# Regrouping the gate computation into one chunk plus three, with the chunk-1 layernorm work, transposes and bias terms rescheduled around it

A Trainium2 kernel in raw Bass, reviewed for correctness before it was run.

## The reference

~~~python
import numpy as np
import jax
import jax.numpy as jnp
def _softmax(x, axis=-1):
    return jax.nn.softmax(x, axis=axis)
def _gelu(x):
    return jax.nn.gelu(x, approximate=True)
def _silu(x):
    return jax.nn.silu(x)
def _sigmoid(x):
    return jax.nn.sigmoid(x)
def _layernorm(x, axis=-1, eps=1e-05):
    m = jnp.mean(x, axis=axis, keepdims=True)
    v = jnp.var(x, axis=axis, keepdims=True)
    return (x - m) / jnp.sqrt(v + eps)
def _scatter_add(tgt, idx, src, axis=0):
    return tgt.at[idx].add(src)
def _segment_sum(src, seg, n):
    return jax.ops.segment_sum(src, seg, n)
kernel_name = 'mk_seq_preln_d1_jaxref_r8_a54337'
def setup_inputs(seed: int=0):
    np.random.seed(seed)
    _w = jnp.asarray
    def _L0_attn_setup():
        import jax, jax.numpy as jnp
        import numpy as np
        DEPTH = 2
        DIM = 128
        SDIM = 32
        B = 32
        S = 64
        EPS = 1e-05
        def _run_selective_scan(x, Wd, bd, Wi, bi, A_log, Wo, bo):
            delta = jax.nn.softplus(jnp.einsum('bsd,dn->bsn', x, Wd) + bd)
            u = jnp.einsum('bsd,dn->bsn', x, Wi) + bi
            decay = jnp.exp(-delta * jax.nn.softplus(A_log))
            drive = delta * u
            def step(h, t):
                d, g = t
                h = d * h + g
                return (h, h)
            h0 = jnp.zeros((x.shape[0], Wd.shape[1]), x.dtype)
            final, hs = jax.lax.scan(step, h0, (decay.swapaxes(0, 1), drive.swapaxes(0, 1)))
            hs = hs.swapaxes(0, 1)
            y = jnp.einsum('bsn,nd->bsd', hs, Wo) + bo
            return (y, final)
        def _reference_tuple_inner(shot_embeddings, Wd, bd, Wi, bi, A_log, Wo, bo, Ws, bs, gamma, beta):
            hidden = shot_embeddings
            class_state = None
            for l in range(Wd.shape[0]):
                hidden, state = _run_selective_scan(hidden, Wd[l], bd[l], Wi[l], bi[l], A_log[l], Wo[l], bo[l])
                class_state = jnp.einsum('bn,nd->bd', state, Ws[l]) + bs[l]
                hidden = hidden + class_state[:, None, :]
            pooled = class_state + hidden.mean(axis=1)
            mu = pooled.mean(axis=-1, keepdims=True)
            var = pooled.var(axis=-1, keepdims=True)
            class_repr = (pooled - mu) / jnp.sqrt(var + EPS) * gamma + beta
            return (class_repr, hidden)
        key = jax.random.key(seed)
        ks = jax.random.split(key, 10)
        sc = 0.02
        return {'shot_embeddings': jax.random.normal(ks[0], (B, S, DIM), jnp.float32), 'Wd': jax.random.normal(ks[1], (DEPTH, DIM, SDIM), jnp.float32) * sc, 'bd': jnp.zeros((DEPTH, SDIM), jnp.float32), 'Wi': jax.random.normal(ks[2], (DEPTH, DIM, SDIM), jnp.float32) * sc, 'bi': jnp.zeros((DEPTH, SDIM), jnp.float32), 'A_log': jax.random.normal(ks[3], (DEPTH, SDIM), jnp.float32), 'Wo': jax.random.normal(ks[4], (DEPTH, SDIM, DIM), jnp.float32) * sc, 'bo': jnp.zeros((DEPTH, DIM), jnp.float32), 'Ws': jax.random.normal(ks[5], (DEPTH, SDIM, DIM), jnp.float32) * sc, 'bs': jnp.zeros((DEPTH, DIM), jnp.float32), 'gamma': jnp.ones((DIM,), jnp.float32), 'beta': jnp.zeros((DIM,), jnp.float32)}
    _L0_attn_in = _L0_attn_setup()
    def _L0_ffn_setup():
        import jax, jax.numpy as jnp
        import numpy as np
        B, S, D, O, E, K = (2, 256, 128, 128, 8, 2)
        key = jax.random.key(seed)
        ks = jax.random.split(key, 6)
        def w(k, shape, fan_in):
            return jax.random.normal(k, shape, jnp.float32) * fan_in ** (-0.5)
        return {'x': jax.random.normal(ks[0], (B, S, D), jnp.float32), 'gate_w': w(ks[1], (E, D), D), 'gate_b': jnp.zeros((E,), jnp.float32), 'w1': w(ks[2], (E, D, O), D), 'b1': jnp.zeros((E, O), jnp.float32), 'w2': w(ks[3], (E, O, O), O), 'b2': jnp.zeros((E, O), jnp.float32), 'w3': w(ks[4], (E, O, O), O), 'b3': jnp.zeros((E, O), jnp.float32)}
    _L0_ffn_in = _L0_ffn_setup()
    _d = {'L0_attn_shot_embeddings': _L0_attn_in['shot_embeddings'], 'L0_attn_Wd': _L0_attn_in['Wd'], 'L0_attn_bd': _L0_attn_in['bd'], 'L0_attn_Wi': _L0_attn_in['Wi'], 'L0_attn_bi': _L0_attn_in['bi'], 'L0_attn_A_log': _L0_attn_in['A_log'], 'L0_attn_Wo': _L0_attn_in['Wo'], 'L0_attn_bo': _L0_attn_in['bo'], 'L0_attn_Ws': _L0_attn_in['Ws'], 'L0_attn_bs': _L0_attn_in['bs'], 'L0_attn_gamma': _L0_attn_in['gamma'], 'L0_attn_beta': _L0_attn_in['beta'], 'L0_ffn_gate_w': _L0_ffn_in['gate_w'], 'L0_ffn_gate_b': _L0_ffn_in['gate_b'], 'L0_ffn_w1': _L0_ffn_in['w1'], 'L0_ffn_b1': _L0_ffn_in['b1'], 'L0_ffn_w2': _L0_ffn_in['w2'], 'L0_ffn_b2': _L0_ffn_in['b2'], 'L0_ffn_w3': _L0_ffn_in['w3'], 'L0_ffn_b3': _L0_ffn_in['b3']}
    _x0 = _d['L0_attn_shot_embeddings']
    _d['L0_attn_shot_embeddings'] = jax.random.normal(jax.random.fold_in(jax.random.key(seed), 1), (4, 512, 128), dtype=_x0.dtype)
    del _x0
    return _d
def reference(L0_attn_shot_embeddings, L0_attn_Wd, L0_attn_bd, L0_attn_Wi, L0_attn_bi, L0_attn_A_log, L0_attn_Wo, L0_attn_bo, L0_attn_Ws, L0_attn_bs, L0_attn_gamma, L0_attn_beta, L0_ffn_gate_w, L0_ffn_gate_b, L0_ffn_w1, L0_ffn_b1, L0_ffn_w2, L0_ffn_b2, L0_ffn_w3, L0_ffn_b3):
    def _L0_attn_ref(shot_embeddings, Wd, bd, Wi, bi, A_log, Wo, bo, Ws, bs, gamma, beta):
        import jax, jax.numpy as jnp
        import numpy as np
        DEPTH = 2
        DIM = 128
        SDIM = 32
        B = 32
        S = 64
        EPS = 1e-05
        def _run_selective_scan(x, Wd, bd, Wi, bi, A_log, Wo, bo):
            delta = jax.nn.softplus(jnp.einsum('bsd,dn->bsn', x, Wd) + bd)
            u = jnp.einsum('bsd,dn->bsn', x, Wi) + bi
            decay = jnp.exp(-delta * jax.nn.softplus(A_log))
            drive = delta * u
            def step(h, t):
                d, g = t
                h = d * h + g
                return (h, h)
            h0 = jnp.zeros((x.shape[0], Wd.shape[1]), x.dtype)
            final, hs = jax.lax.scan(step, h0, (decay.swapaxes(0, 1), drive.swapaxes(0, 1)))
            hs = hs.swapaxes(0, 1)
            y = jnp.einsum('bsn,nd->bsd', hs, Wo) + bo
            return (y, final)
        def _reference_tuple_inner(shot_embeddings, Wd, bd, Wi, bi, A_log, Wo, bo, Ws, bs, gamma, beta):
            hidden = shot_embeddings
            class_state = None
            for l in range(Wd.shape[0]):
                hidden, state = _run_selective_scan(hidden, Wd[l], bd[l], Wi[l], bi[l], A_log[l], Wo[l], bo[l])
                class_state = jnp.einsum('bn,nd->bd', state, Ws[l]) + bs[l]
                hidden = hidden + class_state[:, None, :]
            pooled = class_state + hidden.mean(axis=1)
            mu = pooled.mean(axis=-1, keepdims=True)
            var = pooled.var(axis=-1, keepdims=True)
            class_repr = (pooled - mu) / jnp.sqrt(var + EPS) * gamma + beta
            return (class_repr, hidden)
        return _reference_tuple_inner(shot_embeddings, Wd, bd, Wi, bi, A_log, Wo, bo, Ws, bs, gamma, beta)[1]
    def _L0_ffn_ref(x, gate_w, gate_b, w1, b1, w2, b2, w3, b3):
        import jax, jax.numpy as jnp
        import numpy as np
        B, S, D, O, E, K = (2, 256, 128, 128, 8, 2)
        probs = jax.nn.softmax(x @ gate_w.T + gate_b, axis=-1)
        _, topi = jax.lax.top_k(probs, K)
        onehot = jax.nn.one_hot(topi, E, dtype=probs.dtype)
        cw = jnp.einsum('bske,bsk->bse', onehot, probs[..., :K])
        out = jnp.zeros(x.shape[:2] + (O,), x.dtype)
        for e in range(E):
            h = jax.nn.relu(x @ w1[e] + b1[e])
            h = jax.nn.relu(h @ w2[e] + b2[e])
            h = h @ w3[e] + b3[e]
            out = out + cw[..., e:e + 1] * h
        return out
    x = L0_attn_shot_embeddings
    x = x + _L0_attn_ref(_layernorm(x, axis=-1), L0_attn_Wd, L0_attn_bd, L0_attn_Wi, L0_attn_bi, L0_attn_A_log, L0_attn_Wo, L0_attn_bo, L0_attn_Ws, L0_attn_bs, L0_attn_gamma, L0_attn_beta)
    x = x + _L0_ffn_ref(_layernorm(x, axis=-1), L0_ffn_gate_w, L0_ffn_gate_b, L0_ffn_w1, L0_ffn_b1, L0_ffn_w2, L0_ffn_b2, L0_ffn_w3, L0_ffn_b3)
    return x
_drawn_inputs = setup_inputs
def setup_inputs(seed=0):
    import zlib
    import numpy as np
    out = dict(_drawn_inputs(seed))
    spreads = {'L0_attn_bd': (0.0, 2.0),
     'L0_attn_bi': (0.0, 0.1),
     'L0_attn_bo': (0.0, 0.1),
     'L0_attn_bs': (0.0, 0.1),
     'L0_attn_gamma': (1.0, 0.2),
     'L0_attn_beta': (0.0, 0.1),
     'L0_ffn_gate_b': (0.0, 0.1),
     'L0_ffn_b1': (0.0, 0.744),
     'L0_ffn_b2': (0.0, 0.517),
     'L0_ffn_b3': (0.0, 0.353)}
    factors = {'L0_attn_Wd': 30.323}
    for name, (base, spread) in spreads.items():
        noise = np.random.default_rng([zlib.crc32(name.encode()), seed]).standard_normal(out[name].shape)
        drawn = base * np.exp(spread * noise) if base else spread * noise
        out[name] = jnp.asarray(drawn.astype(out[name].dtype))
    for name, factor in factors.items():
        out[name] = (out[name] * factor).astype(out[name].dtype)
    return out
~~~

## The kernel before

This version passed the check below.

Parts that the change does not touch are left out, as marked.

~~~python
from contextlib import ExitStack
import concourse.bass as bass
from concourse import mybir
F32 = mybir.dt.float32
F16 = mybir.dt.float16
ALU = mybir.AluOpType
ACT = mybir.ActivationFunctionType
AX = mybir.AxisListType
P = 128
B, S, D = 4, 512, 128
N = 32
L = 2
E = 8
J = S // P
ITEMS = J * E
EPS = 1e-5
WARM = (9, 0, 8)
AHEAD = 2
LAG2, LAG3 = 2, 4
DEPTH = 4
NORM_ACT, NORM_POOL, NORM_VECTOR = ((0,), (0, 1)), ((3,), (2, 3)), (1, 2)
GSTEPS = 18
CAP = 20.0
FAR = -1e30
R_BO, R_BS, R_BD, R_BI, R_A = 0, L, 2 * L, 3 * L, 4 * L
ROWS_SCAN = 5 * L
R_B1, R_B2, R_GW = ROWS_SCAN, ROWS_SCAN + E, ROWS_SCAN + 2 * E
ROWS_FFN = 3 * E
ROWS = ROWS_SCAN + ROWS_FFN
def program(nc, x_in, Wd, bd, Wi, bi, A_log, Wo, bo, Ws, bs, gate_w, gate_b, w1, b1, w2, b2, w3, b3, out):
    with ExitStack() as ctx:
        def sb(name, shape, dt=F32):
            return ctx.enter_context(nc.sbuf_tensor(name, shape, dt))
        def sem(name):
            return ctx.enter_context(nc.semaphore(name))
        bank = [ctx.enter_context(nc.psum_tensor(f"bank{i}", [P, 512], F32)) for i in range(8)]
        ZD, ZI = bank[0], bank[1]
        Z2H = [bank[0:2], [bank[7], bank[2]]]
        XT = bank[2:6]
        RB = bank[2]
        PROJ = [*bank[3:6], bank[2]]
        IDLE = bank[5]
        MISC = bank[6]
        WCEN, COMP = bank[7], bank[7]
        TR2 = [bank[7], bank[6], bank[6], bank[7]]
        GATE, CWT, B3P = bank[7], bank[7], [bank[6], bank[7], bank[6], bank[7]]
        Z1, Z2, Y = bank[0:2], bank[3:5], [bank[5], bank[2]]
        ident = sb("ident", [P, P])
        centre = sb("centre", [P, P])
        of_batch = sb("of_batch", [P, B])
        of_tile = sb("of_tile", [B * E, B])
        eps = sb("eps", [P, 1])
        first = sb("first", [P, E])
        rows = sb("rows", [ROWS_SCAN, P])
        rows_ffn = sb("rows_ffn", [ROWS_FFN, P])
        cols = sb("cols", [P, ROWS])
        wdi = sb("wdi", [P, L, 2, N])
        wcen = sb("wcen", [P, 2, N])
        wos0 = sb("wos0", [2 * N, D])
        wosT = sb("wosT", [P, 2, B, N])
        wdi1 = sb("wdi1", [P, 2, B, N])
        bobs = sb("bobs", [P, 2, D])
        bsum1 = sb("bsum1", [P, D])
        bsum0 = sb("bsum0", [P, 1])
        comp = sb("comp", [P, 2, 2, P])
        wos1 = sb("wos1", [P, 2, D])
        wo1 = sb("wo1", [P, B, D])
        ws1 = sb("ws1", [P, B, D])
        const2 = sb("const2", [P, 2])
        bias2 = sb("bias2", [P, 2])
        spa = sb("spa", [P, 4, L])
# ... lines 72 to 111 left out
        T = J * B
        lg = sb("lg", [P, T, E])
        dl = sb("dl", [P, T, E])
        m1 = sb("m1", [P, T])
# ... lines 116 to 120 left out
        top2 = sb("top2", [P, T, E])
        ex = sb("ex", [P, T, E])
        den = sb("den", [P, T])
        pr = sb("pr", [P, T, 2])
        cw = sb("cw", [P, T, E])
        cwT = sb("cwT", [B * E, J, P])
        x_here = [sem(f"x_here{b}") for b in range(B)]
        w_here = [sem(f"w_here{i}") for i in range(3)]
# ... lines 129 to 141 left out
        biased, last_done, proj_mm = sem("biased"), sem("last_done"), sem("proj_mm")
        ln_stat, ln_log, ln_rstd, ln_nmr, norm_act, norm_pool, norm_vector, ln_tr, ln_hi, ln_lo = (
            sem(n) for n in ("ln_stat", "ln_log", "ln_rstd", "ln_nmr", "norm_act", "norm_pool", "norm_vector", "ln_tr", "ln_hi", "ln_lo"))
        gate_mm, gate_step, gate_exp, cwT_mm, cwT_done, b3_mm, b3_added = (
            sem(n) for n in ("gate_mm", "gate_step", "gate_exp", "cwT_mm", "cwT_done", "b3_mm", "b3_added"))
        wh_done, wl_done = sem("wh_done"), sem("wl_done")
        dve = sem("dve")
        z1_mm, z2_mm, y_mm = sem("z1_mm"), sem("z2_mm"), sem("y_mm")
        r1_done, h1_done, l1_done, r2_done, h2_done = (
            sem(n) for n in ("r1_done", "h1_done", "l1_done", "r2_done", "h2_done"))
        l2_pool, l2_dve, y_used = sem("l2_pool"), sem("l2_dve"), sem("y_used")
        last_tiles, stored = sem("last_tiles"), sem("stored")
        block = ctx.enter_context(nc.Block())
# ... lines 155 to 173 left out
        def over_items(eng, step, lag):
            for c in range(AHEAD):
                for k in range(E):
                    step(c, k)
            with eng.Fori(AHEAD, J) as c:
                for k in range(E):
                    step(c, k)
            for k in range(lag):
                step(J, k)
        def place(c, k):
            return c * E + k if isinstance(c, int) and c < AHEAD else None
        HALVES = [slice(0, S // 2), slice(S // 2, S)]
        def by_batch(psum):
            return psum[:, :].rearrange("p (b d) -> p b d", b=B)
        @block.sync
        def _(sp):
            for b in range(B):
                sp.dma_start(xt[:, :, b, :], x_in[b].rearrange("(j p) d -> p j d", p=P)).then_inc(x_here[b], 16)
            for r, v in ((R_BD, bd), (R_BI, bi), (R_A, A_log)):
                sp.dma_start(rows[r:r + L, :].rearrange("l (b n) -> l b n", b=B),
                             v.unsqueeze(1).to_broadcast([L, B, N])).then_inc(rows_here, 16)
            for r, v in ((R_BO, bo), (R_BS, bs)):
                sp.dma_start(rows[r:r + L, :], v).then_inc(rows_here, 16)
            for i, w in enumerate((w1, w2, w3)):
                sp.dma_start(wf[:, i, :, :], w.rearrange("e d o -> d e o")).then_inc(w_here[i], 16)
            for c in range(J - 1):
                sp.wait_ge(y_used, (c + 1) * E)
                sp.dma_start(out[:, c * P:(c + 1) * P, :].rearrange("b p d -> p b d"), xt[:, c, :, :]).then_inc(stored, 16)
            for b in range(B):
                if b < B - 1:
                    sp.wait_ge(last_tiles, b + 1)
                else:
                    sp.wait_ge(y_used, ITEMS)
                sp.dma_start(out[b, S - P:S, :], xt[:, J - 1, b, :]).then_inc(stored, 16)
            sp.wait_ge(stored, 16 * (J - 1 + B))
        @block.gpsimd
        def _(pool):
            pool.memset(ident[:, :], 0.0).then_inc(ident_done, 1)
            pool.wait_ge(ident_done, 1)
            pool.affine_select(out=ident[:, :], in_=ident[:, :], compare_op=ALU.not_equal, fill=1.0, base=0,
                               pattern=[[-1, P]], channel_multiplier=1).then_inc(ident_done, 1)
            for w, v in enumerate((Wo, Ws)):
# ... lines 216 to 223 left out
            pool.wait_ge(wos1_here, 32)
            for w, to in enumerate((wo1, ws1)):
                pool.tensor_tensor(to[:, :, :], wos1[:, w, :].unsqueeze(1).to_broadcast([P, B, D]),
                                   of_batch[:, :].unsqueeze(2).to_broadcast([P, B, D]), ALU.mult).then_inc(blocks_done, 1)
            pool.wait_ge(b3_here, 16)
            pool.wait_ge(blocks_done, 2)
            pool.tensor_tensor(b3d[:, :, :], b3r[:, :].unsqueeze(1).to_broadcast([B * E, B, D]),
                               of_tile[:, :].unsqueeze(2).to_broadcast([B * E, B, D]), ALU.mult).then_inc(blocks_done, 1)
            pool.wait_ge(bobs_here, 32)
            pool.tensor_tensor(bsum1[:, :], bobs[:, 0, :], bobs[:, 1, :], ALU.add).then_inc(biased, 1)
# ... lines 234 to 236 left out
            for j in range(J):
                pool.tensor_tensor(xt[:, j, :, :], xt[:, j, :, :], bsum1[:, :].unsqueeze(1).to_broadcast([P, B, D]), ALU.add).then_inc(biased, 1)
            for i in range(3):
                pool.wait_ge(wh_done, i + 1)
                pool.tensor_tensor(wl[:, i, :, :], wf[:, i, :, :], wh[:, i, :, :], ALU.subtract).then_inc(wl_done, 1)
            def normalise(j):
                pool.wait_ge(ln_nmr, j + 1)
                if j >= 2:
                    pool.wait_ge(ln_tr, j - 1)
                for t in NORM_POOL[min(j, 1)]:
                    done = pool.tensor_scalar(xn[:, j % 2, t, :], xt[:, j, t, :], rstd[:, j, t:t + 1], nmr[:, j, t:t + 1],
                                              ALU.mult, ALU.add)
                done.then_inc(norm_pool, 1)
            normalise(0)
            normalise(1)
            def step(c, k):
                item = (c, k)
                if place(c, k) in (3, 5):
                    normalise({3: 2, 5: 3}[place(c, k)])
                if real(item):
                    pool.wait_ge(r1_done, at(item))
# ... lines 258 to 268 left out
        def _(act):
# ... lines 270 to 284 left out
            for l in range(L):
                if l == 0:
                    act.wait_ge(comp_mm, 1)
                    act.wait_ge(masks_done, 1)
                    for b in range(B):
                        blk = slice(b * N, (b + 1) * N)
                        done = act.activation(comp[:, :, :, blk], COMP[:, :].rearrange("p (w k m) -> p w k m", w=2, k=2)[:, :, :, blk],
                                              ACT.Copy, scale=of_batch[:, b:b + 1])
# ... lines 293 to 305 left out
                if l == 0:
                    act.wait_ge(a_done, 1)
                for i, h in enumerate(HALVES):
                    act.wait_ge(z_delta, 2 * l + i + 1)
                    act.activation(decay[:, h], delta[:, h], ACT.Exp, scale=nspa[:, l:l + 1]).then_inc(z_decay, 1)
                for i in ((0, 1), (2,))[l]:
                    act.wait_ge(w_here[i], 16)
                    act.activation(wh[:, i, :, :], wf[:, i, :, :], ACT.Copy).then_inc(wh_done, 1)
            def rstd_of(j):
                act.wait_ge(ln_stat, j + 1)
                act.activation(lnv[:, j, :], mv[:, j, :, 1], ACT.Ln, bias=eps[:, :]).then_inc(ln_log, 1)
                act.wait_ge(ln_log, j + 1)
                act.activation(rstd[:, j, :], lnv[:, j, :], ACT.Exp, scale=-0.5).then_inc(ln_rstd, 1)
            def normalise(j):
                act.wait_ge(ln_nmr, j + 1)
                if j >= 2:
                    act.wait_ge(ln_tr, j - 1)
                for t in NORM_ACT[min(j, 1)]:
                    done = act.activation(xn[:, j % 2, t, :], xt[:, j, t, :], ACT.Identity, bias=nmr[:, j, t:t + 1],
                                          scale=rstd[:, j, t:t + 1])
                done.then_inc(norm_act, 1)
            def high(j):
                act.wait_ge(ln_tr, j + 1)
                act.activation(xh[:, j, :], TR2[j][:, :], ACT.Copy).then_inc(ln_hi, 1)
            def gate_exps(h):
                tiles = slice(h * T // 2, (h + 1) * T // 2)
                act.wait_ge(gate_step, GSTEPS * h + 3)
                act.activation(ex[:, tiles, :], dl[:, tiles, :], ACT.Exp).then_inc(gate_exp, 1)
            rstd_of(0)
            normalise(0)
            high(0)
            rstd_of(1)
            normalise(1)
            meanwhile = {0: [(high, 1)], 1: [(rstd_of, 2)], 2: [(gate_exps, 0)], 3: [(normalise, 2)], 4: [(rstd_of, 3)],
                         5: [(high, 2), (normalise, 3)], 6: [(high, 3)], 9: [(gate_exps, 1)]}
            def step(c, k):
                item = (c, k)
                if real(item):
                    act.wait_ge(z1_mm, at(item))
                    wait(act, l1_done, at(item, 1 - DEPTH))
                    bias = cols[:, R_B1 + k:R_B1 + k + 1]
                    act.activation(r1[:, k % DEPTH, :], Z1[k % 2][:, :], ACT.Relu, bias=bias).then_inc(r1_done, 1)
                    wait(act, z2_mm, at(item, 1 - DEPTH))
                    act.activation(h1[:, k % DEPTH, :], Z1[k % 2][:, :], ACT.Relu, bias=bias).then_inc(h1_done, 1)
                item = back(c, k, LAG2)
                if real(item):
                    e = item[1]
                    act.wait_ge(z2_mm, at(item))
                    wait_l2(act, item, 1 - DEPTH)
                    act.activation(r2[:, e % DEPTH, :], Z2[e % 2][:, :], ACT.Relu, bias=cols[:, R_B2 + e:R_B2 + e + 1]).then_inc(r2_done, 1)
                for work, j in meanwhile.get(place(c, k), []):
                    work(j)
            over_items(act, step, LAG2)
        @block.vector
        def _(v):
            steps = [0]
            def then(done):
                steps[0] += 1
                done.then_inc(dve, 1)
# ... lines 365 to 369 left out
            v.wait_ge(ident_done, 2)
            v.tensor_scalar(centre[:, :], ident[:, :], -1.0 / D, None, ALU.add).then_inc(centre_done, 1)
            v.tensor_reduce(of_batch[:, :], ident[:, :].rearrange("p (b n) -> p b n", b=B), AX.X, ALU.add).then_inc(masks_done, 1)
            v.tensor_reduce(of_tile[:, :], ident[0:B * E, 0:B * E].rearrange("p (t e) -> p t e", t=B), AX.X, ALU.add).then_inc(masks_done, 1)
            for b in range(B):
                v.wait_ge(x_here[b], 16)
# ... lines 376 to 383 left out
            v.wait_ge(var_done, 2)
            v.tensor_tensor(var[:, 2, :, :], var[:, 1, :, :], var[:, 1, :, :], ALU.mult).then_inc(var_done, 1)
            v.wait_ge(var_done, 3)
            v.scalar_tensor_tensor(var[:, 3, :, :], var[:, 2, :, :], D / 4.0, var[:, 0, :, :], ALU.mult, ALU.add).then_inc(var_done, 1)
            v.tensor_copy(wdi1[:, :, :, :], wdi[:, 1, :, :].unsqueeze(2).to_broadcast([P, 2, B, N]))
            v.wait_ge(wosT_mm, 1)
            v.tensor_copy(wosT[:, :, :, :], MISC[:, 64:64 + 2 * N].rearrange("p (w n) -> p w n", w=2).unsqueeze(2).to_broadcast([P, 2, B, N])).then_inc(wosT_done, 1)
            v.wait_ge(rstd1_done, 1)
            v.tensor_copy(rexp[:, :, :, :], rstd1[:, :, :].rearrange("p b j -> p j b").unsqueeze(3).to_broadcast([P, J, B, N])).then_inc(rexp_done, 1)
            for l in range(L):
                if l == 0:
                    v.wait_ge(zd_mm, 1)
                    for i, h in enumerate(HALVES):
                        v.wait_ge(rb_done, i + 1)
                        v.tensor_tensor(zd[:, h], ZD[:, h], rb[:, h], ALU.mult).then_inc(zd_done, 1)
                    v.wait_ge(rowsT_mm, 1)
                    v.tensor_copy(cols[:, 0:ROWS_SCAN], MISC[:, 0:ROWS_SCAN]).then_inc(cols_done, 1)
# ... lines 401 to 411 left out
                if l == 0:
                    v.tensor_scalar(spa[:, 0, :], cols[:, R_A:R_A + L], CAP, None, ALU.min).then_inc(a_low, 1)
                    v.tensor_tensor(bsum0[:, :], cols[:, R_BO:R_BO + 1], cols[:, R_BS:R_BS + 1], ALU.add).then_inc(bsum_done, 1)
                    v.wait_ge(zi_mm, 1)
                    v.tensor_tensor(zi[:, :], ZI[:, :], rb[:, :], ALU.mult).then_inc(zi_done, 1)
                    v.wait_ge(a_act, 2)
                    then(v.tensor_tensor(spa[:, 3, :], cols[:, R_A:R_A + L], spa[:, 2, :], ALU.max))
                    v.tensor_scalar(nspa[:, :], spa[:, 3, :], -1.0, None, ALU.mult).then_inc(a_done, 1)
                    v.wait_ge(comp_mm, 2)
                    v.tensor_tensor(const2[:, :], MISC[:, 128:130], cols[:, R_BD + 1:R_BI + 2:L], ALU.add).then_inc(const_done, 1)
                    v.wait_ge(zi_done, 1)
                def scan(i):
# ... lines 424 to 428 left out
                    v.tensor_tensor_scan(hs[:, l, h], decay[:, h], drive[:, h],
                                         0.0 if i == 0 else hs[:, l, h.start - 1:h.start], ALU.mult, ALU.add).then_inc(scanned, 1)
                for i, h in enumerate(HALVES):
                    v.wait_ge(z_log, 2 * l + i + 1)
# ... lines 433 to 439 left out
                    v.wait_ge(z_delta, 2 * l + i + 1)
                    v.scalar_tensor_tensor(drive[:, h], zs[i][1], bias_i, delta[:, h], ALU.add, ALU.mult).then_inc(z_drive, 1)
                if l == 1:
                    v.wait_ge(ffn_rowsT_mm, 1)
# ... lines 444 to 449 left out
            v.wait_ge(scanned, 2 * L)
            v.tensor_copy(last[:, :], hs[:, 1, S - 1:S].to_broadcast([P, P])).then_inc(last_done, 1)
            v.wait_ge(ffn_cols_done, 1)
            then(v.tensor_copy(gw16[:, 0, :], cols[:, R_GW:R_GW + E]))
            v.tensor_tensor(gw16[:, 1, :], cols[:, R_GW:R_GW + E], gw16[:, 0, :], ALU.subtract)
            def add_proj(j):
                v.wait_ge(biased, j + 2)
                v.wait_ge(proj_mm, j + 1)
                then(v.tensor_tensor(xt[:, j, :, :], xt[:, j, :, :], by_batch(PROJ[j]), ALU.add))
            def low(j):
                v.wait_ge(ln_hi, j + 1)
                v.tensor_tensor(xl[:, j, :], TR2[j][:, :], xh[:, j, :], ALU.subtract).then_inc(ln_lo, 1)
            def weave(big, small):
                small = list(small)
                for work in big:
                    if small:
                        small.pop(0)()
                    work()
                for work in small:
                    work()
            def statistics(j, small=(), between=None):
                def moments(t):
                    done = v.bn_stats(stats2[:, j, t, :], xt[:, j, t, :])
                    if t == B - 1:
                        steps[0] += 1
                        done.then_inc(dve, 1)
                        if between:
                            between()
                        v.wait_ge(dve, steps[0])
                def aggregate(t):
                    done = v.bn_aggr(mv[:, j, t, :], stats2[:, j, t, :])
                    if t == B - 1:
                        done.then_inc(ln_stat, 1)
                weave([lambda t=t, f=f: f(t) for f in (moments, aggregate) for t in range(B)], small)
            def shift(j):
                v.wait_ge(ln_rstd, j + 1)
                v.wait_ge(ln_stat, j + 1)
                v.scalar_tensor_tensor(nmr[:, j, :], mv[:, j, :, 0], -1.0, rstd[:, j, :], ALU.mult, ALU.mult).then_inc(ln_nmr, 1)
            def gate_steps(h, which):
                return [lambda n=n: gate(h, n) for n in which]
            def gate(h, *which):
                tiles = slice(h * T // 2, (h + 1) * T // 2)
                wide = [P, T // 2, E]
                def over_e(t):
                    return t[:, tiles].unsqueeze(2).to_broadcast(wide)
                firsts = first[:, :].unsqueeze(1).to_broadcast(wide)
                for n in which:
                    if n == 0:
                        v.wait_ge(gate_mm, h + 1)
                        done = v.tensor_tensor(lg[:, tiles, :], GATE[:, 0:T // 2 * E].rearrange("p (t e) -> p t e", e=E),
                                               gb[:, :].unsqueeze(1).to_broadcast(wide), ALU.add)
                        done.then_inc(gate_step, 1)
                        continue
                    v.wait_ge(gate_step, GSTEPS * h + n)
                    if n == 1:
                        done = v.tensor_reduce(m1[:, tiles], lg[:, tiles, :], AX.X, ALU.max)
                    elif n == 2:
                        done = v.tensor_tensor(dl[:, tiles, :], lg[:, tiles, :], over_e(m1), ALU.subtract)
                    elif n == 3:
                        done = v.scalar_tensor_tensor(sc[:, tiles, :], dl[:, tiles, :], 0.0, firsts, ALU.is_equal, ALU.mult)
                    elif n in (4, 10):
                        done = v.tensor_reduce(ms[:, tiles], sc[:, tiles, :], AX.X, ALU.max)
                    elif n == 5:
                        done = v.tensor_tensor(top1[:, tiles, :], sc[:, tiles, :], over_e(ms), ALU.is_equal)
                    elif n == 6:
                        done = v.scalar_tensor_tensor(lg[:, tiles, :], top1[:, tiles, :], FAR, dl[:, tiles, :], ALU.mult, ALU.add)
                    elif n == 7:
                        done = v.tensor_reduce(m2[:, tiles], lg[:, tiles, :], AX.X, ALU.max)
                    elif n == 8:
                        done = v.tensor_tensor(eq[:, tiles, :], lg[:, tiles, :], over_e(m2), ALU.is_equal)
                    elif n == 9:
                        done = v.tensor_tensor(sc[:, tiles, :], eq[:, tiles, :], firsts, ALU.mult)
                    elif n == 11:
                        done = v.tensor_tensor(top2[:, tiles, :], sc[:, tiles, :], over_e(ms), ALU.is_equal)
                    elif n == 12:
                        v.wait_ge(gate_exp, h + 1)
                        done = v.tensor_reduce(den[:, tiles], ex[:, tiles, :], AX.X, ALU.add)
                    elif n == 13:
                        done = v.reciprocal(den[:, tiles], den[:, tiles])
                    elif n == 14:
                        done = v.tensor_tensor(pr[:, tiles, :], ex[:, tiles, 0:2], den[:, tiles].unsqueeze(2).to_broadcast([P, T // 2, 2]), ALU.mult)
                    elif n == 15:
                        done = v.tensor_tensor(top1[:, tiles, :], top1[:, tiles, :], pr[:, tiles, 0:1].to_broadcast(wide), ALU.mult)
                    elif n == 16:
                        done = v.tensor_tensor(top2[:, tiles, :], top2[:, tiles, :], pr[:, tiles, 1:2].to_broadcast(wide), ALU.mult)
                    else:
                        done = v.tensor_tensor(cw[:, tiles, :], top1[:, tiles, :], top2[:, tiles, :], ALU.add)
                    done.then_inc(gate_step, 1)
            v.wait_ge(pool_const, 1)
            add_proj(0)
            statistics(0)
            shift(0)
            v.wait_ge(ln_nmr, 1)
            for t in NORM_VECTOR:
                done = v.tensor_scalar(xn[:, 0, t, :], xt[:, 0, t, :], rstd[:, 0, t:t + 1], nmr[:, 0, t:t + 1], ALU.mult, ALU.add)
            done.then_inc(norm_vector, 1)
            add_proj(1)
            statistics(1, between=lambda: low(0))
            shift(1)
            add_proj(2)
            add_proj(3)
            statistics(2, between=lambda: low(1))
            v.wait_ge(gb_here, 16)
            gate(0, 0, 1, 2, 3, 4)
            def cwT_copy(h):
                v.wait_ge(cwT_mm, h + 1)
                v.tensor_copy(cwT[:, 2 * h:2 * h + 2, :], CWT[0:B * E, 256:512].rearrange("p (j q) -> p j q", j=2)).then_inc(cwT_done, 1)
            def add_b3(j):
                v.wait_ge(b3_mm, j + 1)
                if j == 0:
                    v.wait_ge(y_used, 6)
                v.tensor_tensor(xt[:, j, :, :], xt[:, j, :, :], by_batch(B3P[j]), ALU.add).then_inc(b3_added, 1)
            def before_sums(i):
                if i == 0:
                    shift(2)
                    statistics(3, gate_steps(0, range(5, 13)))
                if i == 1:
                    gate(0, *range(13, GSTEPS))
            def after_sums(i):
                if i in (2, 10):
                    cwT_copy(i // 10)
                if i == 2:
                    shift(3)
                if i in (3, 5):
                    low({3: 2, 5: 3}[i])
                if i in (7, 9, 12, 13):
                    add_b3({7: 0, 9: 1, 12: 2, 13: 3}[i])
            def step(c, k):
                i = place(c, k)
                item = (c, k)
                if real(item):
                    q = k % DEPTH
                    v.wait_ge(r2_done, at(item))
                    wait(v, y_mm, at(item, 1 - DEPTH))
                    v.tensor_copy(h2[:, q, :], r2[:, q, :]).then_inc(h2_done, 1)
                    if k % 2 == 1:
                        v.wait_ge(h2_done, at(item))
                        v.tensor_tensor(l2[:, q, :], r2[:, q, :], h2[:, q, :], ALU.subtract).then_inc(l2_dve, 1)
                if i is not None:
                    before_sums(i)
                item = back(c, k, LAG3 - LAG2)
                if real(item):
                    chunk, e = item
                    v.wait_ge(y_mm, at(item))
                    wait(v, y_used, at(item, 0))
                    if i in (2, 10):
                        v.wait_ge(gate_step, GSTEPS * (i // 10 + 1))
                    if i in (8, 10, E * AHEAD - 1):
                        v.wait_ge(b3_added, {8: 1, 10: 2}.get(i, J))
                    def weigh(t):
                        y = xt[:, chunk, t, :]
                        done = v.scalar_tensor_tensor(y, Y[e % 2][:, t * D:(t + 1) * D], cw[:, chunk * B + t, e:e + 1], y, ALU.mult, ALU.add)
                        if t == B - 1:
                            done.then_inc(y_used, 1)
                        elif isinstance(chunk, int) and chunk * E + e == ITEMS - 1:
                            done.then_inc(last_tiles, 1)
                    small = gate_steps(1, range(5 * (i - 6), min(5 * (i - 5), GSTEPS))) if i in (6, 7, 8, 9) else []
                    weave([lambda t=t: weigh(t) for t in range(B)], small)
                if i is not None:
                    after_sums(i)
            over_items(v, step, LAG3 - LAG2)
        @block.tensor
        def _(pe):
            def keep_warm(n):
                for _ in range(n):
                    pe.matmul(IDLE[:, 0:P], ident[:, :], ident[:, :], start=True, stop=True)
            pe.wait_ge(ident_done, 2)
            for b in range(B):
                pe.wait_ge(x_here[b], 16)
                for j in range(J):
                    done = pe.transpose(XT[b][:, j * P:(j + 1) * P], xt[:, j, b, :], ident[:, :])
                done.then_inc(xT_mm, 1)
                if b == 0:
                    pe.wait_ge(wdi_here, 32)
                    pe.wait_ge(centre_done, 1)
                    pe.matmul(WCEN[:, 0:2 * N], centre[:, :], wdi[:, 0, :, :], start=True, stop=True).then_inc(wcen_mm, 1)
            pe.wait_ge(wos_here, 32)
            pe.transpose(MISC[:, 64:64 + 2 * N], wos0[:, :], ident[0:2 * N, 0:2 * N]).then_inc(wosT_mm, 1)
            pe.wait_ge(wcen_done, 1)
            pe.wait_ge(xT_done, B)
            for kind, z, z_mm in ((0, ZD, zd_mm), (1, ZI, zi_mm)):
# ... lines 631 to 633 left out
                if kind == 0:
                    pe.wait_ge(rexp_done, 1)
                    for j in range(J):
                        done = pe.transpose(RB[:, j * P:(j + 1) * P], rexp[:, j, :, :], ident[:, :])
                    done.then_inc(rb_mm, 1)
                    pe.wait_ge(wosT_done, 1)
                    pe.wait_ge(rows_here, 16 * 5)
                    pe.transpose(MISC[:, 0:ROWS_SCAN], rows[:, :], ident[0:ROWS_SCAN, 0:ROWS_SCAN]).then_inc(rowsT_mm, 1)
                    for w in range(2):
                        done = pe.matmul(COMP[:, w * 2 * P:(w + 1) * 2 * P], wosT[:, w, :, :], wdi1[:, :, :, :], start=True, stop=True)
# ... lines 644 to 665 left out
            pe.wait_ge(bias_done, 1)
            pe.transpose(MISC[:, 0:ROWS_FFN], rows_ffn[:, :], ident[0:ROWS_FFN, 0:ROWS_FFN]).then_inc(ffn_rowsT_mm, 1)
            keep_warm(WARM[2])
            pe.wait_ge(blocks_done, 2)
            pe.wait_ge(scanned, 3)
            def proj_hidden(j):
                if j == J // 2:
                    pe.wait_ge(scanned, 4)
                pe.matmul(PROJ[j][:, :], hs[:, 1, j * P:(j + 1) * P], wo1[:, :, :], start=True, stop=False)
            def proj_class(j):
                if j == 0:
                    pe.wait_ge(last_done, 1)
                pe.matmul(PROJ[j][:, :], last[:, :], ws1[:, :, :], start=False, stop=True).then_inc(proj_mm, 1)
            for j in range(J - 1):
                proj_hidden(j)
                proj_class(j)
            def transposes(j):
                pe.wait_ge(norm_act, j + 1)
                pe.wait_ge(norm_pool, j + 1)
                if j == 0:
                    pe.wait_ge(norm_vector, 1)
                if j == 3:
                    pe.wait_ge(cwT_done, 1)
                for t in range(B):
                    done = pe.transpose(TR2[j][:, t * P:(t + 1) * P], xn[:, j % 2, t, :], ident[:, :])
                done.then_inc(ln_tr, 1)
            def gates(h):
                pe.wait_ge(ln_lo, 2 * h + 2)
                if h == 1:
                    pe.wait_ge(gate_step, 1)
                    pe.wait_ge(cwT_done, 1)
                for n in range(T // 2):
                    j, to, tok = 2 * h + n // B, GATE[:, n * E:(n + 1) * E], slice(n % B * P, (n % B + 1) * P)
                    pe.matmul(to, xh[:, j, tok], gw16[:, 0, :], start=True, stop=False)
                    pe.matmul(to, xl[:, j, tok], gw16[:, 0, :], start=False, stop=False)
                    done = pe.matmul(to, xh[:, j, tok], gw16[:, 1, :], start=False, stop=True)
                done.then_inc(gate_mm, 1)
            def weights_transposed(h):
                pe.wait_ge(gate_step, GSTEPS * (h + 1))
                if h == 1:
                    pe.wait_ge(b3_added, 2)
                for n in range(2):
                    j = 2 * h + n
                    done = pe.transpose(CWT[0:B * E, 256 + n * P:256 + (n + 1) * P], cw[:, j * B:(j + 1) * B, :], ident[:, :])
                done.then_inc(cwT_mm, 1)
            def b3_term(j):
                if j == 0:
                    pe.wait_ge(blocks_done, 3)
                    pe.wait_ge(ln_lo, J)
                elif j == 1:
                    pe.wait_ge(gate_step, GSTEPS + 1)
                elif j == 3:
                    pe.wait_ge(cwT_done, 2)
                else:
                    pe.wait_ge(cwT_done, 2)
                    pe.wait_ge(b3_added, 1)
                pe.matmul(B3P[j][:, :], cwT[:, j, :], b3d[:, :, :], start=True, stop=True).then_inc(b3_mm, 1)
            transposes(0)
            proj_hidden(J - 1)
            meanwhile = {0: [(proj_class, 3), (transposes, 1)], 5: [(transposes, 2), (weights_transposed, 0)], 6: [(transposes, 3)], 9: [(gates, 1), (b3_term, 0)],
                          10: [(b3_term, 1)], 13: [(weights_transposed, 1)], 14: [(b3_term, 2)], 15: [(b3_term, 3)]}
            def step(c, k):
                item = (c, k)
                i = place(c, k)
                if real(item):
                    layernormed = c + 1 if i is not None else J
                    if i == 0:
                        pe.wait_ge(wl_done, 1)
                    if k == 0:
                        pe.wait_ge(ln_hi, layernormed)
                    wait(pe, h1_done, at(item, -1))
                    z = Z1[k % 2][:, :]
                    pe.matmul(z, wh[:, 0, k, :], xh[:, c, :], start=True, stop=False)
                    pe.matmul(z, wl[:, 0, k, :], xh[:, c, :], start=False, stop=False)
                    if k == 0:
                        pe.wait_ge(ln_lo, layernormed)
                    pe.matmul(z, wh[:, 0, k, :], xl[:, c, :], start=False, stop=True).then_inc(z1_mm, 1)
                if i == 2:
                    gates(0)
                item = back(c, k, LAG2)
                if real(item):
                    e, q = item[1], item[1] % DEPTH
                    if i == LAG2:
                        pe.wait_ge(wl_done, 2)
                    if i in (LAG2, LAG2 + 1):
                        pe.wait_ge(ln_stat, e + 1)
                    wait(pe, r2_done, at(item, -1))
                    pe.wait_ge(h1_done, at(item))
                    z = Z2[e % 2][:, :]
                    pe.matmul(z, wh[:, 1, e, :], h1[:, q, :], start=True, stop=False)
                    pe.matmul(z, wl[:, 1, e, :], h1[:, q, :], start=False, stop=False)
                    pe.wait_ge(l1_done, at(item))
                    pe.matmul(z, wh[:, 1, e, :], l1[:, q, :], start=False, stop=True).then_inc(z2_mm, 1)
                item = back(c, k, LAG3)
                if real(item):
                    e, q = item[1], item[1] % DEPTH
                    wait(pe, y_used, at(item, -1))
                    if i == LAG3:
                        pe.wait_ge(wl_done, 3)
                    if i in (LAG3, LAG3 + 1):
                        pe.wait_ge(ln_stat, e + 3)
                    pe.wait_ge(h2_done, at(item))
                    for n, (h, w) in enumerate(((h2, wh), (h2, wl), (l2, wh))):
# ... lines 769 to 773 left out
                    done.then_inc(y_mm, 1)
                for work, j in meanwhile.get(i, []):
                    work(j)
            over_items(pe, step, LAG3)
_INS = ["L0_attn_shot_embeddings", "L0_attn_Wd", "L0_attn_bd", "L0_attn_Wi", "L0_attn_bi", "L0_attn_A_log", "L0_attn_Wo",
        "L0_attn_bo", "L0_attn_Ws", "L0_attn_bs", "L0_ffn_gate_w", "L0_ffn_gate_b", "L0_ffn_w1", "L0_ffn_b1", "L0_ffn_w2",
        "L0_ffn_b2", "L0_ffn_w3", "L0_ffn_b3"]
def kernel(**inputs):
# ... lines 782 to 786 left out
    for name in _INS:
        a = _np.ascontiguousarray(inputs[name])
        arrays[f"in_{name}"] = a
        args.append(nc.dram_tensor(f"in_{name}", a.shape, mybir.dt.from_np(a.dtype), kind="ExternalInput").ap())
    args.append(nc.dram_tensor("result", [B, S, D], F32, kind="ExternalOutput").ap())
# ... lines 792 to 795 left out
~~~

## The change

The gate, top-2 selection and softmax for chunk 0 start as soon as chunk 0 is layernormed, instead of waiting for chunks 0 and 1 together. `GROUPS = ((0, 1), (1, J))` splits the token tiles into 4 and 12. The first group's steps are woven into the projection adds and statistics of chunks 2 and 3. Chunk 1's normalise, transposes and high/low split move a little later, and the `CWT` columns and `B3P` banks are rearranged so that the per-chunk b3 terms still fit in banks 6 and 7.

~~~diff
--- before.py
+++ after.py
@@ -18,8 +18,9 @@
 AHEAD = 2
 LAG2, LAG3 = 2, 4
 DEPTH = 4
 NORM_ACT, NORM_POOL, NORM_VECTOR = ((0,), (0, 1)), ((3,), (2, 3)), (1, 2)
+GROUPS = ((0, 1), (1, J))
 GSTEPS = 18
 CAP = 20.0
 FAR = -1e30
 R_BO, R_BS, R_BD, R_BI, R_A = 0, L, 2 * L, 3 * L, 4 * L
@@ -42,9 +43,9 @@
         IDLE = bank[5]
         MISC = bank[6]
         WCEN, COMP = bank[7], bank[7]
         TR2 = [bank[7], bank[6], bank[6], bank[7]]
-        GATE, CWT, B3P = bank[7], bank[7], [bank[6], bank[7], bank[6], bank[7]]
+        GATE, CWT, B3P = bank[7], bank[7], [bank[6], bank[6], bank[7], bank[6]]
         Z1, Z2, Y = bank[0:2], bank[3:5], [bank[5], bank[2]]
         ident = sb("ident", [P, P])
         centre = sb("centre", [P, P])
         of_batch = sb("of_batch", [P, B])
@@ -327,17 +328,16 @@
             def high(j):
                 act.wait_ge(ln_tr, j + 1)
                 act.activation(xh[:, j, :], TR2[j][:, :], ACT.Copy).then_inc(ln_hi, 1)
             def gate_exps(h):
-                tiles = slice(h * T // 2, (h + 1) * T // 2)
+                tiles = slice(B * GROUPS[h][0], B * GROUPS[h][1])
                 act.wait_ge(gate_step, GSTEPS * h + 3)
                 act.activation(ex[:, tiles, :], dl[:, tiles, :], ACT.Exp).then_inc(gate_exp, 1)
             rstd_of(0)
             normalise(0)
             high(0)
             rstd_of(1)
-            normalise(1)
-            meanwhile = {0: [(high, 1)], 1: [(rstd_of, 2)], 2: [(gate_exps, 0)], 3: [(normalise, 2)], 4: [(rstd_of, 3)],
+            meanwhile = {0: [(normalise, 1)], 1: [(gate_exps, 0), (rstd_of, 2)], 2: [(high, 1)], 3: [(normalise, 2)], 4: [(rstd_of, 3)],
                          5: [(high, 2), (normalise, 3)], 6: [(high, 3)], 9: [(gate_exps, 1)]}
             def step(c, k):
                 item = (c, k)
                 if real(item):
@@ -487,17 +487,18 @@
                 v.scalar_tensor_tensor(nmr[:, j, :], mv[:, j, :, 0], -1.0, rstd[:, j, :], ALU.mult, ALU.mult).then_inc(ln_nmr, 1)
             def gate_steps(h, which):
                 return [lambda n=n: gate(h, n) for n in which]
             def gate(h, *which):
-                tiles = slice(h * T // 2, (h + 1) * T // 2)
-                wide = [P, T // 2, E]
+                tiles = slice(B * GROUPS[h][0], B * GROUPS[h][1])
+                count = tiles.stop - tiles.start
+                wide = [P, count, E]
                 def over_e(t):
                     return t[:, tiles].unsqueeze(2).to_broadcast(wide)
                 firsts = first[:, :].unsqueeze(1).to_broadcast(wide)
                 for n in which:
                     if n == 0:
                         v.wait_ge(gate_mm, h + 1)
-                        done = v.tensor_tensor(lg[:, tiles, :], GATE[:, 0:T // 2 * E].rearrange("p (t e) -> p t e", e=E),
+                        done = v.tensor_tensor(lg[:, tiles, :], GATE[:, 0:count * E].rearrange("p (t e) -> p t e", e=E),
                                                gb[:, :].unsqueeze(1).to_broadcast(wide), ALU.add)
                         done.then_inc(gate_step, 1)
                         continue
                     v.wait_ge(gate_step, GSTEPS * h + n)
@@ -526,9 +527,9 @@
                         done = v.tensor_reduce(den[:, tiles], ex[:, tiles, :], AX.X, ALU.add)
                     elif n == 13:
                         done = v.reciprocal(den[:, tiles], den[:, tiles])
                     elif n == 14:
-                        done = v.tensor_tensor(pr[:, tiles, :], ex[:, tiles, 0:2], den[:, tiles].unsqueeze(2).to_broadcast([P, T // 2, 2]), ALU.mult)
+                        done = v.tensor_tensor(pr[:, tiles, :], ex[:, tiles, 0:2], den[:, tiles].unsqueeze(2).to_broadcast([P, count, 2]), ALU.mult)
                     elif n == 15:
                         done = v.tensor_tensor(top1[:, tiles, :], top1[:, tiles, :], pr[:, tiles, 0:1].to_broadcast(wide), ALU.mult)
                     elif n == 16:
                         done = v.tensor_tensor(top2[:, tiles, :], top2[:, tiles, :], pr[:, tiles, 1:2].to_broadcast(wide), ALU.mult)
@@ -545,36 +546,36 @@
             done.then_inc(norm_vector, 1)
             add_proj(1)
             statistics(1, between=lambda: low(0))
             shift(1)
-            add_proj(2)
-            add_proj(3)
-            statistics(2, between=lambda: low(1))
             v.wait_ge(gb_here, 16)
-            gate(0, 0, 1, 2, 3, 4)
+            weave([lambda: add_proj(2), lambda: add_proj(3)], gate_steps(0, range(0, 2)))
+            statistics(2, gate_steps(0, range(2, 10)))
+            gate(0, 10)
             def cwT_copy(h):
                 v.wait_ge(cwT_mm, h + 1)
-                v.tensor_copy(cwT[:, 2 * h:2 * h + 2, :], CWT[0:B * E, 256:512].rearrange("p (j q) -> p j q", j=2)).then_inc(cwT_done, 1)
+                chunks = slice(*GROUPS[h])
+                v.tensor_copy(cwT[:, chunks, :], CWT[0:B * E, chunks.start * P:chunks.stop * P].rearrange("p (j q) -> p j q", q=P)).then_inc(cwT_done, 1)
             def add_b3(j):
                 v.wait_ge(b3_mm, j + 1)
-                if j == 0:
-                    v.wait_ge(y_used, 6)
+                if j < 2:
+                    v.wait_ge(y_used, (6, 10)[j])
                 v.tensor_tensor(xt[:, j, :, :], xt[:, j, :, :], by_batch(B3P[j]), ALU.add).then_inc(b3_added, 1)
             def before_sums(i):
                 if i == 0:
                     shift(2)
-                    statistics(3, gate_steps(0, range(5, 13)))
+                    statistics(3, gate_steps(0, range(11, GSTEPS)))
                 if i == 1:
-                    gate(0, *range(13, GSTEPS))
+                    low(1)
             def after_sums(i):
                 if i in (2, 10):
                     cwT_copy(i // 10)
                 if i == 2:
                     shift(3)
                 if i in (3, 5):
                     low({3: 2, 5: 3}[i])
-                if i in (7, 9, 12, 13):
-                    add_b3({7: 0, 9: 1, 12: 2, 13: 3}[i])
+                if i in (7, 11, 12, 13):
+                    add_b3({7: 0, 11: 1, 12: 2, 13: 3}[i])
             def step(c, k):
                 i = place(c, k)
                 item = (c, k)
                 if real(item):
@@ -593,10 +594,10 @@
                     v.wait_ge(y_mm, at(item))
                     wait(v, y_used, at(item, 0))
                     if i in (2, 10):
                         v.wait_ge(gate_step, GSTEPS * (i // 10 + 1))
-                    if i in (8, 10, E * AHEAD - 1):
-                        v.wait_ge(b3_added, {8: 1, 10: 2}.get(i, J))
+                    if i in (8, 12, E * AHEAD - 1):
+                        v.wait_ge(b3_added, {8: 1, 12: 2}.get(i, J))
                     def weigh(t):
                         y = xt[:, chunk, t, :]
                         done = v.scalar_tensor_tensor(y, Y[e % 2][:, t * D:(t + 1) * D], cw[:, chunk * B + t, e:e + 1], y, ALU.mult, ALU.add)
                         if t == B - 1:
@@ -689,42 +690,37 @@
                 for t in range(B):
                     done = pe.transpose(TR2[j][:, t * P:(t + 1) * P], xn[:, j % 2, t, :], ident[:, :])
                 done.then_inc(ln_tr, 1)
             def gates(h):
-                pe.wait_ge(ln_lo, 2 * h + 2)
+                pe.wait_ge(ln_lo, GROUPS[h][1])
                 if h == 1:
                     pe.wait_ge(gate_step, 1)
                     pe.wait_ge(cwT_done, 1)
-                for n in range(T // 2):
-                    j, to, tok = 2 * h + n // B, GATE[:, n * E:(n + 1) * E], slice(n % B * P, (n % B + 1) * P)
+                for n in range(B * (GROUPS[h][1] - GROUPS[h][0])):
+                    j, to, tok = GROUPS[h][0] + n // B, GATE[:, n * E:(n + 1) * E], slice(n % B * P, (n % B + 1) * P)
                     pe.matmul(to, xh[:, j, tok], gw16[:, 0, :], start=True, stop=False)
                     pe.matmul(to, xl[:, j, tok], gw16[:, 0, :], start=False, stop=False)
                     done = pe.matmul(to, xh[:, j, tok], gw16[:, 1, :], start=False, stop=True)
                 done.then_inc(gate_mm, 1)
             def weights_transposed(h):
                 pe.wait_ge(gate_step, GSTEPS * (h + 1))
-                if h == 1:
-                    pe.wait_ge(b3_added, 2)
-                for n in range(2):
-                    j = 2 * h + n
-                    done = pe.transpose(CWT[0:B * E, 256 + n * P:256 + (n + 1) * P], cw[:, j * B:(j + 1) * B, :], ident[:, :])
+                for j in range(*GROUPS[h]):
+                    done = pe.transpose(CWT[0:B * E, j * P:(j + 1) * P], cw[:, j * B:(j + 1) * B, :], ident[:, :])
                 done.then_inc(cwT_mm, 1)
             def b3_term(j):
                 if j == 0:
                     pe.wait_ge(blocks_done, 3)
                     pe.wait_ge(ln_lo, J)
-                elif j == 1:
-                    pe.wait_ge(gate_step, GSTEPS + 1)
-                elif j == 3:
-                    pe.wait_ge(cwT_done, 2)
+                    pe.wait_ge(cwT_done, 1)
                 else:
                     pe.wait_ge(cwT_done, 2)
-                    pe.wait_ge(b3_added, 1)
+                    pe.wait_ge(b3_added, {1: 1, 2: 1, 3: 2}[j])
                 pe.matmul(B3P[j][:, :], cwT[:, j, :], b3d[:, :, :], start=True, stop=True).then_inc(b3_mm, 1)
             transposes(0)
             proj_hidden(J - 1)
-            meanwhile = {0: [(proj_class, 3), (transposes, 1)], 5: [(transposes, 2), (weights_transposed, 0)], 6: [(transposes, 3)], 9: [(gates, 1), (b3_term, 0)],
-                          10: [(b3_term, 1)], 13: [(weights_transposed, 1)], 14: [(b3_term, 2)], 15: [(b3_term, 3)]}
+            meanwhile = {0: [(proj_class, 3)], 1: [(transposes, 1)], 5: [(transposes, 2), (weights_transposed, 0)],
+                         6: [(transposes, 3)], 9: [(gates, 1), (b3_term, 0)], 13: [(weights_transposed, 1)],
+                         14: [(b3_term, 1), (b3_term, 2)], 15: [(b3_term, 3)]}
             def step(c, k):
                 item = (c, k)
                 i = place(c, k)
                 if real(item):
@@ -739,9 +735,9 @@
                     pe.matmul(z, wl[:, 0, k, :], xh[:, c, :], start=False, stop=False)
                     if k == 0:
                         pe.wait_ge(ln_lo, layernormed)
                     pe.matmul(z, wh[:, 0, k, :], xl[:, c, :], start=False, stop=True).then_inc(z1_mm, 1)
-                if i == 2:
+                if i == 0:
                     gates(0)
                 item = back(c, k, LAG2)
                 if real(item):
                     e, q = item[1], item[1] % DEPTH
~~~

## The check

The check is the build for the chip, then a run in the instruction-level simulator with its race detector on. The run must end, and the outputs must be finite and agree with the reference within bounds. The ways it can end:

A. it passes
B. a data race: two accesses to the same memory (SBUF, PSUM or DRAM) that nothing orders, a PSUM bank conflict among them
C. a semaphore race: a wait that different increments can meet, or an increment or clear that is not ordered with a wait and can change what the wait sees
D. deadlock or hang: instructions wait on each other for ever, whether the build finds the cycle, the simulator stops, or the run times out
E. NaN or inf turns up in an output or on the way
F. wrong values: finite, but they differ from the reference by more than the check allows
G. a read of memory that was never written or still holds another tile's data, or an access out of bounds
H. the build refuses the kernel: no space, an operand or instruction that the hardware rules do not allow, or a check of the builder such as low-precision accumulation
I. the chip stops the program with an error

## The review, before the run

Conventions inferred from use: `at(item)` is index+1 and `at(item, d)` is index+d. `place` gives i = 0..15 for the two unrolled chunks.

**Bank 6, chunk 1 to chunk 2 (least trusted).** `TR2` is `[bank[7], bank[6], bank[6], bank[7]]`, so `transposes(2)` overwrites what `transposes(1)` left. Its readers are `high(1)` on Scalar and `low(1)` on Vector.
- `transposes(2)` waits only for `norm_act` 3 and `norm_pool` 3. Both normalisations wait for `ln_nmr` 3, which `shift(2)` raises.
- Before the change, `low(1)` ran inside `statistics(2, between=...)`. It preceded `ln_stat` 3, then `rstd_of(2)`, `shift(2)`, the normalisations and `transposes(2)`, so the order was implied.
- Now `shift(2)` is in `before_sums(0)` and `low(1)` is in `before_sums(1)`, so that chain no longer covers `low(1)`.

Other PE waits up to the end of i = 5, where `transposes(2)` stands:
- Z1 of item 5 needs `h1_done` 4.
- Z2 of item 3 needs `r2_done` 2, `h1_done` 4 and `l1_done` 4.
- Y of item 1 needs `ln_stat` 4, `h2_done` 2 and, presumably in the omitted lines, item 1's l2 (`l2_dve` 1).
- `ln_stat` 4 comes from Vector step 0. `h2_done` 2 and `l2_dve` 1 come from the start of Vector step 1, ahead of `before_sums(1)`.
- The next `ln_lo` wait that would cover `low(1)` is `ln_lo` 2 at i = 8.

Nothing orders Vector's read of bank 6 before PE's write. `high(1)` is safe, because it precedes `normalise(2)` on Scalar.

The overlap is also likely in time. PE stalls at i = 5 on Vector's long step 0 and is released by l2 of item 1. It then has four short matmuls left before the transposes. Vector starts `low(1)` directly after that l2 and reads 512 fp32 columns from PSUM, roughly 0.65 µs. The Trainium skill's PSUM page calls a TensorE write against a VectorE access in one bank and quadrant a collision.

**Bank 7: safe.**
- `gates(0)` at i = 0 follows the `ln_hi` 1 and `ln_lo` 1 waits, so `TR2[0]` has been read.
- `weights_transposed(0)` waits for `gate_step` 18, after GATE was read.
- `transposes(3)` waits for `cwT_done` 1.
- `gates(1)` waits for `ln_lo` 4 and `cwT_done` 1.
- `weights_transposed(1)` waits for `gate_step` 36.
- `b3_term(2)` waits for `cwT_done` 2.

**Bank 6 later: safe.** `b3_term(0)` waits for `ln_lo` J. Terms 1 and 3 wait for `b3_added` 1 and 2.

**Banks 2 to 5: safe.** `add_proj(2)` and `add_proj(3)` precede `ln_stat` 3, and Y waits for `ln_stat` 3 and 4.

**Counts.** Group 0 performs steps 0–1, 2–9, 10 and 11–17, which is 18 = `GSTEPS`. Group 1 still runs 0–17 over i = 6..9. `gate_mm`, `cwT_mm` and `cwT_done` reach 2. `b3_mm` and `b3_added` reach 4.

**Deadlock: none found.**
- `gate(0, 0)` needs `gate_mm` 1, which needs `ln_lo` 1 from the earlier `low(0)`.
- `add_proj(3)` needs `proj_mm` 4, issued at the end of PE step 0.
- `gate_exps(0)` needs `gate_step` 3 from the start of `statistics(2)`. `rstd_of(2)` needs `ln_stat` 3, ahead of Vector's step 0.
- `cwT_copy(1)` at Vector 10 needs PE 13, whose demands include `y_used` 8 and `h2_done` 10, both already met.
- `add_b3(1)` at Vector 11 needs PE 14, which needs `y_used` 9 and `h2_done` 11.

**`xt` updates: safe.** `add_b3(1)` waits for `y_used` 10 and step 12 waits for `b3_added` 2, so the chunk-1 read-modify-writes are ordered.

**`xn` slots: safe.** `normalise(2)` waits for `ln_tr` 1 and `normalise(3)` for `ln_tr` 2.

**Shapes: safe.** GATE uses 32 or 96 columns. CWT uses columns 0–127, then 128–511, and the copy's `q=P` split matches `cwT[:, chunks, :]`. The arithmetic is unchanged.

Chances: A 7%, B 86%, C 1%, D 2%, E 0.5%, F 2%, G 0.5%, H 0.5%, I 0.5%.
Forecast: B

## The result

The version failed with a data race.

~~~text
PsumBankConflict: PSUM bank conflict (core 0): PE WRITE(bank6) and the earlier DVE READ(bank6) both use PSUM bank 6, partitions 0-31, and nothing orders them: the earlier instruction is DVE instruction #130 and engine PE is only synchronized with DVE instructions through #129. Two engines may not access one 2048-byte PSUM bank within the same 32-partition quadrant at the same time, reads included and whether or not their bytes overlap (here partitions 0-127 on DVE and 0-127 on PE): the bank is one single-ported RAM per partition and the hardware does not arbitrate. On trn2 the NEFF runs to completion and NRT reports TRAINIUM_NC_ERROR_TYPE_PSUM_COLLISION (NRT_EXEC_COMPLETED_WITH_ERR, code 1004), a colliding read can return corrupted data and a colliding Activation or DVE write is mostly dropped; measured for every pairing of a PE write, an Activation read or write and a DVE read or write in one block, clean across quadrants and across banks. Order the two with a semaphore wait, or put them on different banks. (neuron-cc's scheduler fences such pairs, in a pass concourse does not run; Tile serializes the accesses to each PSUM bank.)
Prior Instruction I-885 : DVE TensorTensor wait:S[ln_hi]>=2 out=[dt.float16@xl_set+512:[[2048, 128], [1, 512]]] in=[dt.float32@bank6_set:[[512, 128], [1, 512]], dt.float16@xh_set+512:[[2048, 128], [1, 512]]] op=AluOpType.subtract  update:S[ln_lo]++1
Current Instruction I-1688 :  PE Matmult wait:S[norm_pool]>=3 out=[dt.float32@bank6_set:[[512, 128], [1, 128]]] in=[dt.float32@ident_set:[[128, 128], [1, 128]], dt.float32@xn_set:[[1024, 128], [1, 128]]] start_tensor_calc=True stop_tensor_calc=True is_transpose=True tile_size=(128, 128) tile_position=(0, 0) 
~~~

## The repair

A later version passed the same check. Against the failing version:

~~~diff
--- before.py
+++ after.py
@@ -679,18 +679,20 @@
                 pe.matmul(PROJ[j][:, :], last[:, :], ws1[:, :, :], start=False, stop=True).then_inc(proj_mm, 1)
             for j in range(J - 1):
                 proj_hidden(j)
                 proj_class(j)
             def transposes(j):
                 pe.wait_ge(norm_act, j + 1)
                 pe.wait_ge(norm_pool, j + 1)
                 if j == 0:
                     pe.wait_ge(norm_vector, 1)
+                if j == 2:
+                    pe.wait_ge(ln_lo, 2)
                 if j == 3:
                     pe.wait_ge(cwT_done, 1)
                 for t in range(B):
                     done = pe.transpose(TR2[j][:, t * P:(t + 1) * P], xn[:, j % 2, t, :], ident[:, :])
                 done.then_inc(ln_tr, 1)
             def gates(h):
                 pe.wait_ge(ln_lo, GROUPS[h][1])
                 if h == 1:
                     pe.wait_ge(gate_step, 1)
~~~

## Why

**The lines.** `TR2 = [bank[7], bank[6], bank[6], bank[7]]` puts the transposes of chunks 1 and 2 in one bank. Vector's `low(1)` reads bank 6 with `v.tensor_tensor(xl[:, j, :], TR2[j][:, :], xh[:, j, :], ALU.subtract)`. PE's `transposes(2)` then overwrites that bank. Its own waits are `norm_act` and `norm_pool` at 3.

**The order before the change.** `low(1)` ran inside `statistics(2, between=lambda: low(1))`, ahead of the aggregate that raises `ln_stat` to 3.
- `rstd_of(2)` waits for `ln_stat` 3 and `shift(2)` waits for `ln_rstd` 3.
- Both `normalise(2)` calls wait for `ln_nmr` 3, and `transposes(2)` waits for them.

Every link came after `low(1)`, so the bank was protected although no line said so. PE's own `ln_stat` 3 wait at i = 4 covered it as well.

**The order after.** The call became `statistics(2, gate_steps(0, range(2, 10)))`, and `low(1)` moved to `before_sums(1)`. `shift(2)` and `statistics(3, ...)` run in `before_sums(0)`, so `ln_nmr` 3 and `ln_stat` 4 are raised before `low(1)`.

At i = 5 PE multiplies Z1 of item 5, Z2 of item 3 and Y of item 1, then runs `transposes(2)`. The latest Vector work these need is item 1's split into `h2` and `l2`, at the start of Vector step 1. The `l2` subtraction is the Vector instruction directly before `low(1)`. That fits the message's "only synchronized with DVE instructions through #129", with `low(1)` as #130. The PE wait on that `l2` lies in lines left out, so this one match is an inference.

The two printed instructions identify the pair without it. The prior one waits `ln_hi` >= 2, reads `bank6_set`, writes `xl_set+512` (chunk 1) and updates `ln_lo`. The current one is a transpose into `bank6_set` that waits `norm_pool` >= 3.

**The repair.** One wait is added in `transposes`:

`if j == 2: pe.wait_ge(ln_lo, 2)`

In the printed code only `low` raises `ln_lo`, on one engine, in the order 0, 1, 2, 3. `low(2)` and `low(3)` come later, in `after_sums(3)` and `after_sums(5)`. A count of 2 therefore means that `low(1)` has finished reading. The wait stands before chunk 2's first transpose into bank 6, so it orders the real read before the real write. It is a cure and does not merely quiet the check.

It closes no cycle. `low(1)` needs `high(1)`, at Scalar step 2, which needs `transposes(1)`, at PE i = 1, before the new wait. The repaired version ran to the end and passed.

**Not involved.** The repair touches no other line. `GROUPS`, the `GATE` and `CWT` columns, the `B3P` banks, the `b3_added` counts and the gate step ranges all stay and passed with it.

**Putting `low(1)` back is no remedy (not run).** On Scalar, `rstd_of(2)` at step 1 precedes `high(1)` at step 2. On Vector, `low(1)` would precede the increment of `ln_stat` to 3. Vector would wait for `high(1)` while Scalar waited at `rstd_of(2)` for Vector. With `high(1)` moved this late, the old place is closed to `low(1)`; the direct wait is the remedy that was run.

**Not settled.** No timing is shown, so how far the read and the write overlap is not known.

## On a chip

Yes, if the two meet in time: the Trainium skill's PSUM page says that a TensorE write and a VectorE read in one bank and quadrant raise `PSUM_COLLISION`, with the run ending in status 1004 and the reader mostly getting wrong data. By the code, a transpose that lands on columns which `low(1)` has not yet read would also leave that part of chunk 1's `xl` computed from chunk 2's values. How often the overlap would occur on a chip is not shown.

## The review in hindsight

The review forecast the right letter and named both accesses. The deciding step was to follow the old indirect chain, from `low(1)` through `ln_stat`, `shift(2)` and the normalisations to `transposes(2)`, and to see that `shift(2)` now precedes `low(1)`.

It then listed PE's remaining waits up to i = 5 with numbers and found that the latest Vector work covered was item 1's `l2`. The message's #129 against #130 agrees with that. The review also placed the next `ln_lo` wait that would cover the read, `ln_lo` 2, at i = 8, which is too late for `transposes(2)`.

Its account of the overlap in time (PE stalled on Vector's long step 0, four short matmuls left, about 0.65 µs of reading) is an estimate that nothing shown confirms. The forecast did not need it, since the message rests only on the missing order.

## What to carry to other kernels

When a reader of a PSUM bank is moved later in its engine's program, find the next access to that bank from another engine, here a write, and check again what orders the two; the old order may have come only through increments that used to follow the read. List every wait the writing engine passes before the write, with counts, and compare the latest work of the reading engine that they cover with the read's new place. If none covers it, a wait at the write on the reader's own completion semaphore is one remedy, as the repair does with `ln_lo`; check that its count cannot be reached before that read ends and that the wait closes no cycle.
